# A change to a kernel

A Trainium2 kernel in Tile. Each change is traced through the code before it is run; then its result is given, and at the end why.

## The inputs

The reference program's inputs, by name, type and shape:

~~~text
x: float32 [4096, 64]
adj: float32 [4096, 4096]
L0_gnn_weight: float32 [64, 64]
L0_gnn_bias: float32 [64]
L1_gnn_W: float32 [64, 64]
L1_gnn_b: float32 [64]
L1_gnn_scale: float32 []
L1_gnn_Wq: float32 [64, 64]
L1_gnn_bq: float32 [64]
L1_gnn_scale_q: float32 []
L1_gnn_Wk: float32 [64, 64]
L1_gnn_bk: float32 [64]
L1_gnn_scale_k: float32 []
L1_gnn_att_bias: float32 []
L1_gnn_att_scale: float32 []
L2_gnn_W1: float32 [64, 64]
L2_gnn_wih1: float32 [192, 64]
L2_gnn_whh1: float32 [192, 64]
L2_gnn_bih1: float32 [192]
L2_gnn_bhh1: float32 [192]
L2_gnn_W2: float32 [64, 64]
L2_gnn_wih2: float32 [192, 64]
L2_gnn_whh2: float32 [192, 64]
L2_gnn_bih2: float32 [192]
L2_gnn_bhh2: float32 [192]
L3_gnn_W: float32 [64, 64]
~~~

## The kernel

This version passes the check below. Parts that the changes do not touch are left out, as marked.

~~~python
import math
from contextlib import ExitStack
import concourse.bass as bass
import concourse.tile as tile
from concourse import mybir
from concourse.masks import make_identity
from concourse._compat import with_exitstack
F32 = mybir.dt.float32
BF16 = mybir.dt.bfloat16
I32 = mybir.dt.int32
AF = mybir.ActivationFunctionType
ALU = mybir.AluOpType
AX = mybir.AxisListType
I16 = mybir.dt.int16
F8 = mybir.dt.float8e4
P = 128
D = 64
NH = 2
CW = 512
# ... lines 20 to 30 left out
def general_kernel(ctx: ExitStack, tc: tile.TileContext, t: dict, out: bass.AP):
    nc = tc.nc
    adjT = t["adjT"]
    N = adjT.shape[0]
    NB = N // P
# ... lines 36 to 38 left out
    const = ctx.enter_context(tc.tile_pool(name="const", bufs=1))
    keep = ctx.enter_context(tc.tile_pool(name="keep", bufs=1))
    adjp = ctx.enter_context(tc.tile_pool(name="adj", bufs=2))
# ... lines 42 to 45 left out
    accp = ctx.enter_context(tc.tile_pool(name="acc", bufs=1, space=bass.MemoryType.PSUM))
# ... lines 47 to 49 left out
    def load(name, shape, src):
        w = const.tile(shape, F32, name=name)
        nc.scalar.dma_start(w, src)
        return w
    def load_aug(name, w_src, b_src):
        w = const.tile([D + 1, w_src.shape[1]], F32, name=name)
        nc.scalar.dma_start(w[:D, :], w_src)
        nc.scalar.dma_start(w[D:D + 1, :], b_src)
        return w
    def load_scalar(name):
        s = t[name]
# ... lines 61 to 67 stand in the diff
        X.append(xh)
    ident = const.tile([P, P], F32, name="ident")
    make_identity(nc, ident)
    w0 = load("w0", [D, D], t["L0_w"])
    b0 = load("b0", [D, 1], t["L0_b"])
    w1 = load_aug("w1", t["L1_WT"], t["L1_b"])
# ... lines 74 to 80 left out
    w3 = load("w3", [D, D], t["L3_w"])
# ... lines 82 to 88 left out
    att_mul = const.tile([P, 1], F32, name="att_mul")
    nc.vector.reciprocal(att_mul, att_scale)
    nc.vector.tensor_scalar(att_mul, att_mul, 2.0, None, op0=ALU.mult)
    att_add = const.tile([P, 1], F32, name="att_add")
# ... lines 93 to 96 left out
    after = const.tile([P, P], F32, name="after")
    nc.vector.tensor_scalar(after, diff, 0.0, None, op0=ALU.is_gt)
# ... lines 99 to 106 left out
    def stat(name="st"):
        return small.tile([P, HB], F32, tag="st", name=name)
    def rows(s, w=D):
        return bcast(s[:, :, None], [P, HB, w])
    def sumsq(v, w=D):
        sq = nm_tile("sq")
# ... lines 113 to 124 left out
    def relu_ln(xh, dst):
        m = stat("mean")
        nc.vector.tensor_reduce(m, xh, AX.X, ALU.add)
        nc.vector.tensor_scalar(m, m, 1.0 / D, None, op0=ALU.mult)
        xc = nm_tile("xc")
        nc.vector.tensor_tensor(xc, xh, rows(m), ALU.subtract)
        v = sumsq(xc)
        nc.vector.tensor_scalar(v, v, 1.0 / D, LN_EPS, op0=ALU.mult, op1=ALU.add)
        nc.scalar.activation(v, v, AF.Sqrt)
        nc.vector.scalar_tensor_tensor(dst, xc, 0.0, rows(recip(v)), op0=ALU.max, op1=ALU.mult)
# ... lines 135 to 148 left out
    def fm_tile(name="fm", **kw):
        return feat.tile([D + 1, HN], F32, tag=kw.pop("tag", "fm"), name=name, **kw)
    def linear(fm, w, k):
        ps = wkp.tile([P, HB, D], F32, tag="wk", name="ps_l")
# ... lines 153 to 155 left out
    def to_nm(src, rows_in, slot, use):
        per = 1024 // slot
        for g in range(HB // per):
            ps = wkp.tile([P, per, slot], F32, tag="wk", name="ps_n")
            for j in range(per):
                b = g * per + j
                nc.tensor.transpose(ps[:, j, :rows_in], src[:rows_in, b * P:(b + 1) * P],
                                    ident[:rows_in, :rows_in])
            use(g * per, per, ps)
# ... lines 165 to 199 left out
    def evac_copy(m):
        def evac(h, accs):
            agg[h] = feat.tile([D + 2, HN], F32, tag="agg", name="agg", bufs=2)
            if m == D:
                nc.vector.memset(agg[h][D:D + 1, :], 1.0)
            for c in range(NCH):
                cols = slice(c * CW, (c + 1) * CW)
                if c % 2:
                    nc.vector.tensor_copy(agg[h][:m, cols], accs[c])
                else:
                    nc.scalar.activation(agg[h][:m, cols], accs[c], AF.Copy)
        return evac
    S = {}
    def s_tile(layer, h, w=D):
        s = keep.tile([P, HB, D + 2], F32, tag="S", name=f"S{layer}_{h}", bufs=4)
        S[layer, h] = s[:, :, :w]
# ... lines 216 to 218 left out
    def pre0(h):
        hn = nm_tile("h0")
        relu_ln(X[h], hn)
        fm = fm_tile("h0T")
        to_fm(hn, fm)
        nc.vector.tensor_copy(s_tile(0, h), linear(fm, w0, D))
    later = {}
    def weigh0(h, i, pair, s, a):
# ... lines 227 to 230 left out
        for j in (1, 0):
            first = i == 0 and j == 1
# ... lines 233 to 256 left out
        def add(g, n, ps):
            nc.vector.tensor_tensor(X[h][:, g:g + n, :], X[h][:, g:g + n, :], ps, ALU.add)
# ... lines 259 to 261 left out
    def lorentz(fm, w, es, dst, negate_time):
# ... lines 263 to 266 left out
        nc.vector.tensor_scalar(tm, tm, es, 1.1, op0=ALU.mult, op1=ALU.add)
        sq = sumsq(hs[:, :, 1:], D - 1)
# ... lines 269 to 276 left out
    def pre1(h):
        hn = nm_tile("h1")
        relu_ln(X[h], hn)
        fm = fm_tile("h1T")
# ... lines 281 to 314 left out
    def post1(h):
# ... lines 316 to 319 left out
        sq = nm_tile("sq1")
# ... lines 321 to 330 left out
    def source2(h, step, g, gT):
        G[step, h], GT[step, h] = g, gT
        to_fm(g, gT)
        nc.vector.tensor_copy(s_tile(2 + step, h), linear(gT, ggc_w[step][0], D))
# ... lines 335 to 338 left out
    def gates(h, step, dst):
        _, wih, whh = ggc_w[step]
# ... lines 341 to 362 left out
        g = nm_tile("g1", tag="g1", bufs=2)
# ... lines 364 to 375 left out
    def artanh(x):
        xc = stat("xc")
        nc.vector.tensor_scalar(xc, x, ARTANH_BOUND, None, op0=ALU.min)
# ... lines 379 to 381 left out
        nc.vector.scalar_tensor_tensor(q, xc, 1.0, q, op0=ALU.add, op1=ALU.mult)
# ... lines 383 to 390 left out
        nc.vector.scalar_tensor_tensor(p, p, 1.0, xc, op0=ALU.add, op1=ALU.mult)
        low = small.tile([P, HB], I32, tag="low", name="low", bufs=2)
        nc.vector.tensor_scalar(low, xc, 0.25, None, op0=ALU.is_lt)
# ... lines 394 to 402 left out
    def pre3(h):
        hn = nm_tile("h3")
        relu_ln(X[h], hn)
        fm = fm_tile("h3T")
# ... lines 407 to 418 left out
        g = recip(g)
        nc.vector.tensor_scalar(g, g, 2.0, None, op0=ALU.mult)
        s = s_tile(4, h, D + 2)
# ... lines 422 to 428 stand in the diff
        def take(g, n, ps):
            nc.scalar.activation(v[:, g:g + n, :], ps[:, :, :D], AF.Copy)
            nc.vector.tensor_copy(den[:, g:g + n], ps[:, :, D])
            nc.vector.tensor_copy(alpha[:, g:g + n], ps[:, :, D + 1])
        to_nm(agg[h], D + 2, P, take)
        sgn = stat("sgn")
# ... lines 435 to 462 left out
NQ = 4
QB = 8
CB = 4
ST = 6 * CB
W0 = float(2.0 ** 27)
ARTANH_POLY = (0.12665942141368103, 0.14198115009486945, 0.20001985304354072, 0.3333331767428446, 1.0000000001971052)
class Layout:
# ... lines 470 to 478 stand in the diff
    def __init__(self, e, dur, ins, outs, run, kinds=()):
        self.e, self.dur, self.ins, self.outs, self.run, self.kinds = e, dur, ins, outs, run, kinds
def names(*aps):
    return [a.tensor.name for a in aps if isinstance(a, bass.AP)]
class Weave:
    LAG = dict(P=0.4, D=0.08, A=0.08, G=0.1, S=3.0)
    def __init__(self):
        self.t = dict.fromkeys("PDAGS", 0.0)
        self.at, self.used = {}, {}
        self.banks = {1: [0.0] * 4, 2: [0.0] * 2}
        self.kind = {}
        self.work, self.back, self.width = [], [], 2
        self.late = 0.0
        self.quiet = False
        self.dma = 0.0
# ... lines 494 to 496 left out
    def ready(self, e, ins, outs=(), kinds=()):
# ... lines 498 to 502 left out
        for k in set(kinds):
            free = sorted(self.banks[k])
# ... lines 505 to 513 left out
    def take(self, kind, make):
        free = self.banks[kind]
# ... lines 516 to 518 left out
        ps = make()
        self.kind[ps.tensor.name] = kind
        return ps
    def free(self, ps):
        k = ps.tensor.name
        self.banks[self.kind.pop(k)].append(self.used[k][0])
    def land(self, k, dur):
        self.dma = max(self.dma, self.t["P"]) + dur
        self.at[k] = self.dma + 2.4, "S"
    def add(self, gen, back=False):
        piece = [gen, None]
        (self.back if back else self.work).append(piece)
        self.step(piece, None)
    def step(self, piece, result):
# ... lines 533 to 556 left out
    def wait(self, ins, outs):
        until = self.ready("P", ins, outs)
# ... lines 559 to 578 left out
    def force(self, back=False):
# ... lines 580 to 582 left out
    def until(self, key, done):
        while key not in done:
            self.force()
    def finish(self):
        while self.work:
            self.force()
TABLES = {AF.Sigmoid: 0, AF.Tanh: 0, AF.Ln: 1, AF.Exp: 2}
class Engine:
    def __init__(self, weave, e, real, later):
        self.weave, self.e, self.real, self.later = weave, e, real, later
    def cost(self, name, n):
        if self.e == "D":
            return max(0.19, 0.13 + 1.09e-3 * n)
        if self.e == "A":
            return 0.2 + 0.9e-3 * n
        return 0.25 + 2.2e-3 * n
    def __getattr__(self, name):
        fn, w = getattr(self.real, name), self.weave
        def call(*args, **kw):
            outs = names(args[0], kw.get("accum_out"))
            ins = names(*args[1:], *(v for k, v in kw.items() if k != "accum_out"))
            n = max(math.prod(a.shape[1:]) for a in args if isinstance(a, bass.AP))
# ... lines 605 to 607 left out
            def run():
                more = 0.0
                if name == "activation" and args[2] in TABLES:
                    more = 1.3 if w.table != TABLES[args[2]] else 0.0
                    w.table = TABLES[args[2]]
                w.book(self.e, dur + more, ins, outs)
                if name == "dma_start":
                    for k in outs:
                        w.land(k, 1.4 if "whole" in k else 0.8)
                return fn(*args, **kw)
# ... lines 618 to 624 left out
def fast_kernel(ctx: ExitStack, tc: tile.TileContext, t: dict, out: bass.AP, flag: bass.AP):
    nc = tc.nc
    adjT = t["adjT"]
    N = adjT.shape[0]
    NB = N // P
    L = Layout()
    const = ctx.enter_context(tc.tile_pool(name="fconst", bufs=1))
    b1p = ctx.enter_context(tc.tile_pool(name="fb1", bufs=8))
    b2p = ctx.enter_context(tc.tile_pool(name="fb2", bufs=20))
    b4p = ctx.enter_context(tc.tile_pool(name="fb4", bufs=6))
# ... lines 635 to 637 left out
    weave = Weave()
    free = weave.free
    def one(name):
        return weave.take(1, lambda: psp.tile([P, CW], F32, tag="one", name=name, bufs=4))
    def two(name):
        return weave.take(2, lambda: psp.tile([P, 2 * CW], F32, tag="two", name=name, bufs=2))
    def bank(kind, name):
        return one(name) if kind == 1 else two(name)[:, :CW]
    def b2(name, shape=(P, QB, D), dtype=F32):
        return b2p.tile(list(shape), dtype, tag="b2", name=name)
    def stat(name, n):
        return small.tile([P, ST], F32, tag="st", name=name)[:, :n]
    V, S_, G_, Y_ = (Engine(weave, e, real, False) for e, real in
# ... lines 651 to 666 stand in the diff
    ident = const.tile([P, P], F32, name="fident")
    make_identity(nc, ident)
    diff = b2("diff", (P, P))
    nc.gpsimd.iota(diff, pattern=[[-1, P]], base=0, channel_multiplier=1, allow_small_or_imprecise_dtypes=True)
    after = b2("after", (P, P))
    V.tensor_scalar(after, diff, 0.0, None, op0=ALU.is_gt)
    tri = const.tile([P, P], BF16, name="ftri")
    V.scalar_tensor_tensor(tri, ident, -MAX_NEIGH, after, op0=ALU.mult, op1=ALU.add)
# ... lines 675 to 696 stand in the diff
        r = stat("rc", v.shape[1])
        yield DV.reciprocal(r, v)
        return r
    def rsqrt(v):
        n = v.shape[1]
# ... lines 702 to 704 left out
        a, u, z = stat("nt", n), stat("nu", n), stat("ny", n)
# ... lines 706 to 708 left out
        yield DV.scalar_tensor_tensor(y, a, 5.0, y, op0=ALU.add, op1=ALU.mult)
        yield DV.tensor_tensor(a, y, y, ALU.mult)
# ... lines 711 to 722 stand in the diff
    def book_pe(o, lhsT, rhs, passes):
        k, m, n = lhsT.shape[0], math.prod(lhsT.shape[1:]), math.prod(rhs.shape[1:])
# ... lines 725 to 728 left out
        weave.book("P", dur + ((0.18 if passes == 4 else 0.115) if tiled != weave.tiled else 0.0), names(lhsT, rhs), names(o))
        weave.tiled = tiled
    def mm(o, lhsT, rhs, start=True, stop=True):
        weave.wait(names(lhsT, rhs), names(o))
        book_pe(o, lhsT, rhs, 4 if lhsT.dtype == F32 else 1)
        nc.tensor.matmul(o, lhsT, rhs, start=start, stop=stop, skip_group_check=True)
# ... lines 735 to 737 left out
    def PE(ins, run, dur, kinds=()):
        return Op("P", dur, names(*ins), (), run, kinds)
    def like(o, rhs):
        return o if len(rhs.shape) == 2 else o.rearrange("p (j n) -> p j n", n=rhs.shape[2])
    def transpose4(src, kind, dst):
        def run():
            ps = bank(kind, "ps_t")
            for j in range(4):
                turn4(ps[:, j * P:(j + 1) * P], src[:, 2 * j:2 * j + 2, :].rearrange("p t d -> p (t d)"))
            return ps
        ps = yield PE([src], run, 0.6, [kind])
        yield AC.activation(dst, ps, AF.Copy)
        free(ps)
    def linear4(fm, weights, kind):
        def run():
            ps = bank(kind, "ps_l")
            for j in range(4):
                mm(ps[:, j * P:(j + 1) * P], fm[:, j * P:(j + 1) * P], weights)
            return ps
# ... lines 757 to 795 stand in the diff
        def run():
            ps = bank(kind, "ps_n")
            for j in range(4):
                turn4(ps[:, j * P:(j + 1) * P], a[:, j * P:(j + 1) * P])
            return ps
        ps = yield PE([a], run, 0.7, [kind])
        return blocks(ps)
# ... lines 803 to 833 stand in the diff
            if j == 15:
                r = stat("odd", 1)
                yield DV.tensor_reduce(r, odd, AX.X, ALU.add)
                yield DV.tensor_tensor(odds, odds, r, ALU.add)
        def run():
            ps = two("flag_ps")
            mm(ps[:1, :1], odds, ones)
            return ps
# ... lines 842 to 870 stand in the diff
                return
            q, b, w0, w1 = waiting[0]
            if b == NB - 1:
                acc[q] = [one(f"acc{c}") for c in (0, 1)]
            for c in (0, 1):
                add_hm(acc[q], 0, b, c, w0[c], b == NB - 1)
            add_hm(acc[q], 0, b - 1, 0, w1[0], False)
            yield
            add_hm(acc[q], 0, b - 1, 1, w1[1], False)
            for i, wt in enumerate((w0, w1)):
                for c in (0, 1):
                    add_lo(acc[q], 0, b - i, c, wt[c], b - i == 0)
            waiting.pop(0)
# ... lines 884 to 896 stand in the diff
                w0 = turn(q, b)
                weave.draw()
                next(first, None)
                weave.draw()
                w1 = turn(q, b - 1)
                weave.draw()
# ... lines 903 to 914 stand in the diff
                        load1(0)
                        depth[0] = 2
            for x in cnt:
                free(x)
        begin1()
        while waiting:
            for _ in sums():
                weave.draw()
    x_spill = {}
# ... lines 924 to 931 stand in the diff
    S1, kT = {}, {}
    def lorentz(hs, e):
        n = len(hs) * QB
        tm, ss = stat("tm", n), stat("ss", n)
        for i, h in enumerate(hs):
            part = slice(i * QB, (i + 1) * QB)
            sq = b2("sq")[:, :, :D - 1]
            yield AC.activation(sq, h[:, :, 1:], AF.Square)
            yield AC.activation(tm[:, part], h[:, :, 0], AF.Sigmoid)
            yield DV.tensor_reduce(ss[:, part], sq, AX.X, ALU.add)
            yield DV.tensor_scalar(tm[:, part], tm[:, part], e[i], 0.1, op0=ALU.mult, op1=ALU.add)
        t2, f = stat("t2", n), stat("f", n)
        yield DV.scalar_tensor_tensor(t2, tm, 2.0, tm, op0=ALU.add, op1=ALU.mult)
# ... lines 945 to 951 left out
    def pre1(q, X):
# ... lines 953 to 956 left out
        fm = b2("h1T", (P, CW))
        yield from transpose4(h, 1, fm)
        hs = b2("hs")
        ps = yield from linear4(fm, w("w1"), 1)
        yield DV.tensor_tensor(hs, blocks(ps), w("b1")[:, None, :].to_broadcast([P, QB, D]), ALU.add)
# ... lines 962 to 965 left out
        fm = b2("hlT", (P, CW))
        yield from transpose4(S1[q], 1, fm)
        hk, hq = b2("hk"), b2("hq")
        for g in range(2):
            def run():
                ps = one("ps_kq")
                for j in range(2):
                    mm(ps[:, j * 2 * P:(j + 1) * 2 * P], fm[:, (2 * g + j) * P:(2 * g + j + 1) * P], w("wkq"))
                return ps
# ... lines 975 to 999 left out
    def weigh(q, i, c):
        kb = kT[i // 4][:, (i % 4) * P:(i % 4 + 1) * P]
        ps = two("score").rearrange("p (j n) -> p j n", j=2)
        for j in range(2):
            half = slice(j * D, (j + 1) * D)
            mm(ps[:, j, :], kb[half, :], qd[q][c][half, :])
        g = b4p.tile([P, 2, CW], F32, tag="b4", name="sig")
        S_.activation(g, ps, AF.Sigmoid, bias=att_add, scale=att_mul)
# ... lines 1008 to 1017 left out
    def stream1():
        acc, behind = [], []
        def add(c, q, i, gs):
            if i == 0:
                acc.append(one(f"acc{c}"))
            for j in range(2):
                b = 2 * i + j
                mm(acc[c][j * D:(j + 1) * D, :], S1[b // QB][:, b % QB, :], gs[c][:, j, :],
                   start=i == 0, stop=i == NB // 2 - 1)
# ... lines 1027 to 1051 left out
    X = {}
    def post1(q, acc, kind):
        a = yield from evac(acc)
        X[q] = b2(f"X{q}")
        yield SY.dma_start(flat(X[q]), x_spill[q])
        sup = b2("sup")
        ps = yield from to_nm(a, kind)
        sq = b2("sq")
        yield AC.activation(sq, ps, AF.Square)
        yield AC.activation(sup, ps, AF.Copy)
        free(ps)
        s = stat("space", QB)
        yield DV.tensor_reduce(s, sq[:, :, 1:], AX.X, ALU.add)
        yield DV.tensor_tensor(s, s, sq[:, :, 0], ALU.subtract)
        a = stat("abs", QB)
        yield DV.tensor_scalar(a, s, -1.0, 1e-8, op0=ALU.mult, op1=ALU.max)
        yield DV.tensor_tensor(s, s, a, ALU.max)
        r = yield from rsqrt(s)
        yield DV.tensor_tensor(sup, sup, rows(r), ALU.mult)
# ... lines 1071 to 1086 stand in the diff
        mx = [b2(f"mx{c}", (P, CW)) for c in (0, 1)]
        xT = b2("xT", (P, CW))
        g = g_spill[step, q]
        Y_.dma_start(mx[0][lo, :], g[lo, :])
        Y_.dma_start(mx[1][hi, :], g[hi, :])
        Y_.dma_start(xT, g)
        state[step, q] = mx, xT
    def sum2(acc, layer, q, bs):
# ... lines 1095 to 1111 left out
    def layer2(step, post):
        layer = 2 + step
        pieces = [range(k * QB, (k + 1) * QB) for k in range(NQ)]
        accs = {}
        for k, bs in enumerate(pieces[:-1]):
            weave.until((layer, k), DONE)
            for q in (0, 1):
                if k == 0:
                    accs[q] = [one(f"acc{c}") for c in (0, 1)]
# ... lines 1121 to 1126 stand in the diff
            for bs in pieces[-1:] if q < 2 else pieces:
                sum2(accs[q], layer, q, bs)
            if step and q == NQ - 1:
                weave.quiet = True
            take2(q, step, accs.pop(q))
            weave.add(post(q))
    def take2(q, step, acc):
        lo, hi = slice(0, D), slice(D, P)
        mx = state[step, q][0]
        mt = b2("mt", (P, CW))
        for c, (own, other) in enumerate(((lo, hi), (hi, lo))):
            S_.activation(mt[other, :], acc[c][own, :], AF.Copy)
# ... lines 1139 to 1149 stand in the diff
            o = ps[0][:, half * CW:(half + 1) * CW]
            for c in (0, 1):
                k = (4 * c + i) * D
                mm(o[lo if c == 0 else hi, :], gw[:, k:k + D], mx[c])
        yield PE(mx, lambda: gate(rz, 0, 0), 0.9, [2, 2])
        yield PE(mx, lambda: gate(ih, 1, 2), 0.9, [2])
        r = b2("r", (P, CW))
        yield AC.activation(r, rz[0][:, :CW], AF.Sigmoid, bias=gate_b[:, 2 * step:2 * step + 1])
        yield PE(mx, lambda: gate(ih, 0, 3), 0.9)
# ... lines 1159 to 1161 left out
        free(ih[0])
        z = b2("z", (P, CW))
        yield AC.activation(z, rz[0][:, CW:], AF.Sigmoid, bias=gate_b[:, 2 * step + 1:2 * step + 2])
        free(rz[0])
        yield AC.activation(r, r, AF.Tanh, bias=gb[:, 2:3])
        yield DV.tensor_tensor(xT, xT, r, ALU.subtract)
        yield DV.tensor_tensor(xT, xT, z, ALU.mult)
        yield DV.tensor_tensor(xT, xT, r, ALU.add)
        return xT
# ... lines 1171 to 1177 stand in the diff
        kind = 1 if q < NQ - 1 else 2
        def run():
            ps = bank(kind, "ps_o")
            for j in range(4):
                turn4(ps[:, j * P:(j + 1) * P], o[:, j * P:(j + 1) * P])
            return ps
        ps = yield PE([o], run, 0.6, [kind])
        yield DV.scalar_tensor_tensor(X[q], blocks(ps), 0.0, X[q], op0=ALU.max, op1=ALU.add)
        free(ps)
        yield from pre3(q, kind)
    def lengths(s):
        yield DV.tensor_scalar(s, s, NORM_EPS2, None, op0=ALU.max)
# ... lines 1190 to 1198 left out
    def artanh2(x, between=()):
        nb = x.shape[1]
        xc = stat("axc", nb)
        yield DV.tensor_scalar(xc, x, ARTANH_BOUND, None, op0=ALU.min)
# ... lines 1203 to 1205 left out
        yield DV.scalar_tensor_tensor(q, xc, 1.0, q, op0=ALU.add, op1=ALU.mult)
# ... lines 1207 to 1209 left out
        yield DV.tensor_scalar(low, xc, 0.25, None, op0=ALU.is_lt)
# ... lines 1211 to 1221 left out
    def pre3(q, kind):
        hn = b2("h3")
        yield from relu_ln(X[q], hn)
        fm = b2("h3T", (P, CW))
        yield from transpose4(hn, kind, fm)
        ps = yield from linear4(fm, w("w3"), kind)
# ... lines 1228 to 1230 left out
        ss = stat("ss", 2 * QB)
        for i, v in enumerate((hn, mx)):
            sq = b2("sq")
# ... lines 1234 to 1240 left out
        yield DV.scalar_tensor_tensor(a, a, 0.5, c, op0=ALU.mult, op1=ALU.mult)
        yield DV.tensor_scalar(a, a, TANH_CLAMP, None, op0=ALU.min)
# ... lines 1243 to 1248 left out
        yield DV.scalar_tensor_tensor(a, a, 2.0, mr, op0=ALU.mult, op1=ALU.mult)
# ... lines 1250 to 1252 left out
        for c in range(2):
            half = slice(c * CB, (c + 1) * CB)
# ... lines 1255 to 1257 left out
            S3[q, c] = b2(f"S3_{q}_{c}", (P, CB, W3), BF16)
            vs.append((v, S3[q, c]))
            nc.gpsimd.memset(S3[q, c][:, :, 3 * e:], 1.0)
        for v, s in vs:
            yield AC.activation(s[:, :, :e], v, AF.Copy)
        for v, s in vs:
            yield DV.tensor_tensor(v, v, s[:, :, :e], ALU.subtract)
        for v, s in vs:
            yield AC.activation(s[:, :, e:2 * e], v, AF.Copy)
# ... lines 1267 to 1273 stand in the diff
            v = [two("acc3")] if place > 1 else [one("acc3") for _ in range(2)]
            dst[u] = lo, [x.rearrange("p (k n) -> p k n", n=256) for x in v]
        start, v = dst[u]
        for d in range(CB):
            o = v[0][:, d, :W3] if len(v) == 1 else v[d // 2][:, d % 2, :W3]
            cols = slice((u % 2) * CW + d * P, (u % 2) * CW + (d + 1) * P)
            for b in range(lo, hi):
                mm(o, A8[u // 2][b // 2][:, b % 2, cols], S3[b // QB, b % QB // CB][:, b % CB, :],
# ... lines 1282 to 1284 left out
    def layer3():
        half = NB // 2
# ... lines 1287 to 1294 left out
        for lo, hi in ((0, 1), (1, 2), (2, 3), (3, 4)):
# ... lines 1296 to 1300 left out
        weave.quiet = False
# ... lines 1302 to 1309 left out
        while weave.back:
# ... lines 1311 to 1314 left out
    group = []
    def summed(u, parts3, alone=False):
        group.append((u, parts3))
# ... lines 1318 to 1324 stand in the diff
        alpha = stat("alpha", CB)
        at = 0
        for ps in dst.pop(u)[1]:
            k = ps.shape[1]
            o = n65[:, at:at + k, :]
            S_.activation(o, ps[:, :, :e], AF.Copy)
            S_.activation(alpha[:, at:at + k], ps[:, :, 3 * e], AF.Copy)
            V.tensor_tensor(o, o, ps[:, :, e:2 * e], ALU.add)
            V.tensor_tensor(o, o, ps[:, :, 2 * e:3 * e], ALU.add)
# ... lines 1334 to 1339 left out
    def post3(parts3):
        nb = CB * len(parts3)
        sgn, den, ss = stat("sgn", nb), stat("den", nb), stat("ss", 2 * nb)
        part = [slice(i * CB, (i + 1) * CB) for i in range(len(parts3))]
        vs = [n65[:, :, :D] for u, (n65, al) in parts3]
        for h, v, (u, (n65, al)) in zip(part, vs, parts3):
# ... lines 1346 to 1348 left out
            sq = b2("sq")
# ... lines 1350 to 1361 left out
        def between():
            yield DV.tensor_tensor(ratio, n[:, nb:], r[:, :nb], ALU.mult)
            for h, v in zip(part, vs):
                yield DV.scalar_tensor_tensor(v, v, 0.0, rows(r[:, nb:][:, h]), op0=ALU.max, op1=ALU.mult)
        a = yield from artanh2(t, between())
        for h, (u, (n65, al)) in zip(part, parts3):
            yield DV.scalar_tensor_tensor(a[:, h], a[:, h], 0.25, al, op0=ALU.mult, op1=ALU.mult)
        yield DV.scalar_tensor_tensor(a, a, ARTANH_MAX, ratio, op0=ALU.min, op1=ALU.mult)
        yield AC.activation(a, a, AF.Tanh)
        for h, v, (u, (n65, al)) in zip(part, vs, parts3):
            yield DV.tensor_tensor(v, v, rows(a[:, h]), ALU.mult)
# ... lines 1373 to 1391 stand in the diff
def pack_consts(given):
    import numpy as np
    L = Layout()
    c = np.zeros((P, L.n), np.float32)
    def put(name, a, r=0, col=0):
        a = np.asarray(a, np.float32)
        s = L.at[name].start + col
        c[r:r + a.shape[0], s:s + a.shape[1]] = a
    def diag(name, a):
        put(name, a)
        put(name, a, D, a.shape[1])
    diag("w0", given("L0_gnn_weight"))
    diag("w1", given("L1_gnn_W").T)
    diag("wkq", np.concatenate([given("L1_gnn_Wk").T, given("L1_gnn_Wq").T], 1))
# ... lines 1406 to 1426 stand in the diff
                put(f"gb{i}", np.concatenate([b, b]).reshape(P, 1), 0, 3 * j + g)
    return c
def kernel(**inputs):
    import numpy as np
    import concourse.bacc as bacc
    from concourse.bass_utils import run_bass_kernel_spmd
    def given(name):
        return np.asarray(inputs[name])
    def row(name):
        return given(name).reshape(1, -1)
# ... lines 1437 to 1443 stand in the diff
        "L1_WkT": transposed("L1_gnn_Wk"), "L1_bk": row("L1_gnn_bk"), "L1_scale_k": row("L1_gnn_scale_k"),
        "L1_att_bias": row("L1_gnn_att_bias"), "L1_att_scale": row("L1_gnn_att_scale"),
        "L3_w": given("L3_gnn_W"),
    }
    for i in (1, 2):
        host[f"L2_W{i}"] = given(f"L2_gnn_W{i}")
        for g in ("ih", "hh"):
            host[f"L2_w{g}{i}T"] = transposed(f"L2_gnn_w{g}{i}")
# ... lines 1452 to 1455 left out
    for name, a in host.items():
        arrays[f"in_{name}"] = np.ascontiguousarray(a)
        aps[name] = nc.dram_tensor(f"in_{name}", a.shape, mybir.dt.from_np(a.dtype), kind="ExternalInput").ap()
    out = nc.dram_tensor("out_x", host["x"].shape, F32, kind="ExternalOutput").ap()
    with tile.TileContext(nc) as tc:
        with tc.tile_pool(name="flag", bufs=1) as flagp:
            flag = flagp.tile([1, 1], I32, name="flag")
            others = fast_kernel(tc, aps, out, flag)
# ... lines 1464 to 1467 stand in the diff
~~~

## The check

Each version is built for the chip and then run in the instruction-level simulator with its race detector on. The run must end, and the outputs must be finite and agree with the reference within bounds. A version can fail by a data race, a semaphore race, a deadlock, NaN or inf, wrong values, a read of memory that it has not written, or a refusal by the build. The simulator fills memory that was never written with NaN and refuses most reads of bytes that still belong to an earlier tile. Tile gives a tile its slot at its first write; tiles of one tag take their slots in the order in which the code first writes them, while other ready work may be reordered; a deadlock over slots is found when the kernel is built.

## Change 1, to the kernel above

~~~diff
--- before.py
+++ after.py
@@ -61,7 +61,7 @@
         return load(name + "_c", [P, 1],
                     bass.AP(tensor=s.tensor, offset=s.offset, ap=[[0, P], [1, 1]]))
     X = []
-    x_nm = t["x"].rearrange("(b p) d -> p b d", p=P)
+    x_nm = t["x"]
     for h in range(NH):
         xh = keep.tile([P, HB, D], F32, name=f"X{h}")
         nc.sync.dma_start(xh, x_nm[:, h * HB:(h + 1) * HB, :])
@@ -422,7 +422,7 @@
         nc.vector.tensor_tensor(s[:, :, :D], mx, rows(g), ALU.mult)
         nc.vector.tensor_scalar(s[:, :, D], g, -1.0, None, op0=ALU.add)
         nc.vector.memset(s[:, :, D + 1], 1.0)
-    out_nm = out.rearrange("(b p) d -> p b d", p=P)
+    out_nm = out
     def post3(h):
         v = nm_tile("num")
         den, alpha = stat("den"), stat("alpha")
@@ -470,9 +470,9 @@
     def __init__(self):
         self.n = 0
         self.at = {}
-        for name, width in (("w0", 2 * D), ("w1", 2 * D), ("wkq", 4 * D), ("gw1", 2 * D), ("gw2", 2 * D),
-                            ("w3", 2 * D), ("b1", D), ("bkq", 2 * D), ("b0", 1), ("gb1", 6), ("gb2", 6),
-                            ("scales", 5), ("g1", 8 * D), ("g2", 8 * D)):
+        for name, width in (("w0", 2 * D), ("w1", 2 * D), ("wkq", 4 * D), ("w3", 2 * D), ("b0", D), ("b1", D),
+                            ("bkq", 2 * D), ("gb1", 6), ("gb2", 6), ("scales", 5),
+                            ("g1", 8 * D), ("g2", 8 * D), ("m1", 5 * D), ("m2", 5 * D)):
             self.at[name] = slice(self.n, self.n + width)
             self.n += width
 class Op:
@@ -651,16 +651,42 @@
                      (("D", nc.vector), ("A", nc.scalar), ("G", nc.gpsimd), ("S", nc.sync)))
     DV, AC, GP, SY = (Engine(weave, x.e, x.real, True) for x in (V, S_, G_, Y_))
     ctx.enter_context(tc.manual_schedule())
+    A8 = [[const.tile([P, 2, 2 * CW], F8, name=f"A{q}_{i}") for i in range(NB // 2)] for q in range(NQ)]
+    tiles = [(q, b) for q in range(NQ) for b in range(NB)[::-1]]
+    def direct(n):
+        return n < 2 or n % 4 == 3
+    whole, fresh = {}, []
+    def load0(n):
+        q, b = tiles[n]
+        a = adjT[b * P:(b + 1) * P, q * 2 * CW:(q + 1) * 2 * CW]
+        if direct(n):
+            whole[n] = b4p.tile([P, 2 * CW], F32, tag="b4", name="whole")
+            Y_.dma_start(whole[n], a)
+        else:
+            weave.land(A8[q][b // 2].tensor.name + "odd" * (b % 2), 1.45)
+            nc.gpsimd.dma_start(A8[q][b // 2][:, b % 2, :], a)
+    def cast0(n):
+        q, b = tiles[n]
+        a, o = whole.pop(n), A8[q][b // 2][:, b % 2, :]
+        if n < 2:
+            S_.activation(o[:, :CW], a[:, :CW], AF.Copy, saturate=False)
+            V.tensor_copy(o[:, CW:], a[:, CW:], saturate=False)
+        else:
+            S_.activation(o, a, AF.Copy, saturate=False)
+        fresh.append(a)
+        weave.at[o.tensor.name + "odd" * (b % 2)] = weave.at[o.tensor.name]
     W = const.tile([P, L.at["scales"].stop], F32, name="W")
-    x_nm = t["x"].rearrange("(b p) d -> p b d", p=P)
+    x_nm = t["x"]
     xq = {}
-    def load_x(q):
+    def load_x(q, eng):
         xq[q] = b2(f"x{q}")
-        Y_.dma_start(xq[q], x_nm[:, q * QB:(q + 1) * QB, :])
-        weave.at[xq[q].tensor.name] = 6.0 + 1.0 * (NQ - 1 - q), "S"
-    for q in range(NQ)[::-1]:
-        load_x(q)
-    S_.dma_start(W, t["consts"][:, :L.at["scales"].stop])
+        eng.dma_start(xq[q], x_nm[:, q * QB:(q + 1) * QB, :])
+    weave.dma = 0.5
+    load0(0)
+    load_x(3, Y_)
+    load0(1)
+    load_x(2, Y_)
+    load0(2)
     def w(name, a=0, b=None):
         s = L.at[name]
         return W[:, s.start + a:s.stop if b is None else s.start + b]
@@ -675,22 +701,25 @@
     upd = const.tile([P, P], BF16, name="fupd")
     V.tensor_scalar(upd, tri, -1.0, 1.0, op0=ALU.mult, op1=ALU.add)
     es = const.tile([P, 3], F32, name="es")
-    S_.activation(es, w("scales", 0, 3), AF.Exp)
     att_mul = const.tile([P, 1], F32, name="fatt_mul")
-    V.reciprocal(att_mul, w("scales", 4, 5))
-    V.tensor_scalar(att_mul, att_mul, 2.0, None, op0=ALU.mult)
     att_add = const.tile([P, 1], F32, name="fatt_add")
-    V.tensor_tensor(att_add, att_mul, w("scales", 3, 4), ALU.add)
     gate_b = const.tile([P, 4], F32, name="gate_b")
-    for i in (1, 2):
-        V.tensor_tensor(gate_b[:, 2 * i - 2:2 * i], w(f"gb{i}", 0, 2), w(f"gb{i}", 3, 5), ALU.add)
-    A8 = [[const.tile([P, 2, 2 * CW], F8, name=f"A{q}_{i}") for i in range(NB // 2)] for q in range(NQ)]
+    def constants():
+        yield AC.activation(es, w("scales", 0, 3), AF.Exp)
+        yield DV.reciprocal(att_mul, w("scales", 4, 5))
+        yield DV.tensor_scalar(att_mul, att_mul, 2.0, None, op0=ALU.mult)
+        yield DV.tensor_tensor(att_add, att_mul, w("scales", 3, 4), ALU.add)
+        for i in (1, 2):
+            yield DV.tensor_tensor(gate_b[:, 2 * i - 2:2 * i], w(f"gb{i}", 0, 2), w(f"gb{i}", 3, 5), ALU.add)
     def rows(s, width=D):
         return s[:, :, None].to_broadcast([P, s.shape[1], width])
-    def squares(v, nb=QB):
-        sq = b2("sq")[:, :nb, :v.shape[2]]
-        yield AC.activation(sq, v, AF.Square)
-        s = stat("ss", nb)
+    def squares(v, dve=False):
+        sq = b2("sq")[:, :v.shape[1], :v.shape[2]]
+        if dve:
+            yield DV.tensor_tensor(sq, v, v, ALU.mult)
+        else:
+            yield AC.activation(sq, v, AF.Square)
+        s = stat("ss", v.shape[1])
         yield DV.tensor_reduce(s, sq, AX.X, ALU.add)
         return s
     def recip(v):
@@ -711,12 +740,12 @@
         yield DV.scalar_tensor_tensor(a, a, -0.5 * (3.0 / 8.0) ** 3, v, op0=ALU.mult, op1=ALU.mult)
         yield DV.scalar_tensor_tensor(z, a, 1.5 * 3.0 / 8.0, y, op0=ALU.add, op1=ALU.mult)
         return z
-    def relu_ln(x, dst):
-        m = stat("mean", QB)
+    def relu_ln(x, dst, dve=False):
+        m = stat("mean", x.shape[1])
         yield DV.tensor_reduce(m, x, AX.X, ALU.add)
-        xc = b2("xc")
+        xc = b2("xc")[:, :x.shape[1]]
         yield DV.scalar_tensor_tensor(xc, rows(m), -1.0 / D, x, op0=ALU.mult, op1=ALU.add)
-        v = yield from squares(xc)
+        v = yield from squares(xc, dve)
         yield DV.tensor_scalar(v, v, 1.0 / D, LN_EPS, op0=ALU.mult, op1=ALU.add)
         r = yield from rsqrt(v)
         yield DV.scalar_tensor_tensor(dst, xc, 0.0, rows(r), op0=ALU.max, op1=ALU.mult)
@@ -757,39 +786,46 @@
         return (yield PE([fm], run, 0.9, [kind]))
     def flat(v):
         return v.rearrange("p b d -> p (b d)")
-    def split3(ps, scale, hm, lo):
-        yield AC.activation(hm[:, :, :D], ps, AF.Copy, scale=scale)
-        r = b2("rest")
+    def split3(ps, scale, hm, lo, psum=True, dve=False):
+        r = b2("rest")[:, :ps.shape[1]]
+        if dve:
+            yield DV.tensor_scalar(hm[:, :, :D], ps, scale, None, op0=ALU.mult)
+        else:
+            yield AC.activation(hm[:, :, :D], ps, AF.Copy, scale=scale)
         yield DV.scalar_tensor_tensor(r, ps, scale, hm[:, :, :D], op0=ALU.mult, op1=ALU.subtract)
-        free(ps)
-        yield AC.activation(hm[:, :, D:], r, AF.Copy)
+        if psum:
+            free(ps)
+        if dve:
+            yield DV.tensor_copy(hm[:, :, D:], r)
+        else:
+            yield AC.activation(hm[:, :, D:], r, AF.Copy)
         yield DV.tensor_tensor(lo, r, hm[:, :, D:], ALU.subtract)
     HM, LO = {}, {}
     DONE = set()
-    def parts(layer, q):
-        HM[layer, q] = b2(f"hm{layer}_{q}", (P, QB, 2 * D), BF16)
-        LO[layer, q] = b1p.tile([P, QB, D], BF16, tag="b1", name=f"lo{layer}_{q}")
-        return HM[layer, q], LO[layer, q]
+    def parts(layer, q, c=None):
+        key, n = ((layer, q), QB) if c is None else ((layer, q, c), CB)
+        HM[key] = b2(f"hm{layer}_{q}", (P, n, 2 * D), BF16)
+        LO[key] = b1p.tile([P, n, D], BF16, tag="b1", name=f"lo{layer}_{q}")
+        return HM[key], LO[key]
+    def source(layer, b):
+        key = layer, b // QB, b % QB // CB
+        return (key, b % CB) if key in HM else (key[:2], b % QB)
     def blocks(v):
         return v.rearrange("p (b d) -> p b d", d=D)
     def add_hm(acc, layer, b, c, rhs, first, last=False):
-        o = like(acc[c], rhs)
-        mm(o, HM[layer, b // QB][:, b % QB, :], rhs, start=first, stop=last)
+        key, i = source(layer, b)
+        mm(like(acc[c], rhs), HM[key][:, i, :], rhs, start=first, stop=last)
     def add_lo(acc, layer, b, c, rhs, last):
-        o = like(acc[c], rhs)[c * D:(c + 1) * D]
-        mm(o, LO[layer, b // QB][:, b % QB, :], rhs, start=False, stop=last)
-    def evac(acc, bias=None):
+        key, i = source(layer, b)
+        mm(like(acc[c], rhs)[c * D:(c + 1) * D], LO[key][:, i, :], rhs, start=False, stop=last)
+    def evac(acc):
         lo, hi = slice(0, D), slice(D, P)
         a, mt = b2("agg", (P, CW)), b2("mt", (P, CW))
         sides = ((lo, hi), (hi, lo))
         for ps, (own, other) in zip(acc, sides):
             yield AC.activation(mt[own, :], ps[other, :], AF.Copy)
         for ps, (own, other) in zip(acc, sides):
-            if bias is None:
-                yield DV.tensor_tensor(a[own, :], ps[own, :], mt[own, :], ALU.add)
-            else:
-                yield DV.scalar_tensor_tensor(a[own, :], ps[own, :], bias[own, :], mt[own, :],
-                                              op0=ALU.add, op1=ALU.add)
+            yield DV.tensor_tensor(a[own, :], ps[own, :], mt[own, :], ALU.add)
             free(ps)
         return a
     def to_nm(a, kind):
@@ -803,31 +839,31 @@
     def a8(q, b):
         v = A8[q][b // 2][:, b % 2, :].rearrange("p (j c n) -> p c j n", c=2, n=P)
         return lambda c: v[:, c]
-    def pre0(q):
-        h = b2("h0")
-        yield from relu_ln(xq[q], h)
-        fm = b2("h0T", (P, CW))
-        yield from transpose4(h, 1, fm)
-        yield from split3(blocks((yield from linear4(fm, w("w0"), 1))), W0, *parts(0, q))
-        DONE.add((0, q))
+    def pre0(q, c=None):
+        x = xq[q] if c is None else xq[q][:, c * CB:(c + 1) * CB]
+        h = b2("h0")[:, :x.shape[1]]
+        dve = q > 1
+        yield from relu_ln(x, h, dve)
+        yield from split3(h, W0, *parts(0, q, c), psum=False, dve=dve)
+        DONE.add((0, q) if c is None else (0, q, c))
     ones = const.tile([P, 1], F32, name="fones")
     V.memset(ones, 1.0)
     odd = const.tile([P, 16], F32, name="odd")
     odds = const.tile([P, 1], F32, name="odds")
     V.memset(odds, 0.0)
     V.memset(odd, 0.0)
-    lead = [13]
-    depth = [5]
+    lead = [13.0]
+    depth = [2]
     def checks():
-        todo = [(b, c) for c in range(NQ) for b in range(NB)]
+        todo = [(b, q) for n, (q, b) in enumerate(tiles) if not direct(n)]
         loaded, n = [], 0
-        while todo or loaded:
-            while todo and len(loaded) < depth[0] and not (loaded and weave.dma > weave.t["P"] + lead[0]):
+        while todo or loaded or fresh:
+            while (todo and len(loaded) < depth[0]
+                   and not (weave.dma > weave.t["P"] + lead[0] and (loaded or fresh))):
                 b, c = todo.pop(0)
-                a = b4p.tile([P, 2 * CW], F32, tag="b4", name="whole")
-                Y_.dma_start(a, adjT[b * P:(b + 1) * P, c * 2 * CW:(c + 1) * 2 * CW])
-                loaded.append(a)
-            a, j = loaded.pop(0), n % 16
+                loaded.append(b4p.tile([P, 2 * CW], F32, tag="b4", name="whole"))
+                Y_.dma_start(loaded[-1], adjT[b * P:(b + 1) * P, c * 2 * CW:(c + 1) * 2 * CW])
+            a, j = (fresh or loaded).pop(0), n % 16
             n += 1
             yield DV.scalar_tensor_tensor(a, a, 0.0, a, op0=ALU.not_equal, op1=ALU.not_equal,
                                           accum_out=odd[:, j:j + 1])
@@ -842,29 +878,29 @@
         ps = yield PE([odds], run, 0.3, [2])
         yield DV.tensor_copy(flag, ps[:1, :1])
         free(ps)
-    tiles = [(q, b) for q in range(NQ) for b in range(NB)[::-1]]
-    def load0(n):
-        if n < len(tiles):
-            q, b = tiles[n]
-            weave.land(A8[q][b // 2].tensor.name, 1.45)
-            nc.gpsimd.dma_start(A8[q][b // 2][:, b % 2, :], adjT[b * P:(b + 1) * P, q * 2 * CW:(q + 1) * 2 * CW])
     def stream0():
         cols = [slice(c * CW, (c + 1) * CW) for c in (0, 1)]
         cnt, acc, waiting = [], {}, []
         def turn(q, b):
             n = q * NB + NB - 1 - b
             a = a8(q, b)
+            weave.at[A8[q][b // 2].tensor.name] = weave.at[A8[q][b // 2].tensor.name + "odd" * (b % 2)]
             wt = b2("w", (P, 2 * CW), I16)
             for c in (0, 1):
                 if b < NB - 1:
                     before = a8(q, b + 1)(c)
                     mm(like(cnt[c], before), upd, before, start=False, stop=False)
                 mm(like(cnt[c], a(c)), tri, a(c), start=b == NB - 1, stop=b == 0)
-                if c == 0 or b % 2 == 0:
+                if c == 0 or b % 2 == 0 or n < 12:
                     S_.activation(wt[:, cols[c]], cnt[c], AF.Relu, scale=-128.0)
                 else:
                     V.tensor_scalar(wt[:, cols[c]], cnt[c], -128.0, 0.0, op0=ALU.mult, op1=ALU.max)
-            load0(n + 12)
+            if n + 12 < len(tiles) and not direct(n + 12):
+                load0(n + 12)
+            if n + 8 < len(tiles) and direct(n + 8):
+                load0(n + 8)
+            if n + 2 in whole:
+                cast0(n + 2)
             return [wt[:, x].bitcast(BF16) for x in cols]
         def sums():
             if not waiting:
@@ -884,13 +920,13 @@
             if b == 1:
                 weave.add(post0(q, acc.pop(q)))
         def here(item):
-            part = 0, item[1] // QB
+            part = source(0, item[1])[0]
             return part in DONE and weave.ready("P", names(LO[part])) <= weave.t["P"]
         for q in range(NQ):
             cnt[:] = [two(f"cnt{c}")[:, :CW] for c in (0, 1)]
             for b in range(1, NB, 2)[::-1]:
                 if len(waiting) > 3:
-                    weave.until((0, waiting[0][1] // QB), DONE)
+                    weave.until(source(0, waiting[0][1])[0], DONE)
                 first = second = iter(())
                 if waiting and (len(waiting) > 3 or here(waiting[0])):
                     first = second = sums()
@@ -903,12 +939,17 @@
                 next(second, None)
                 weave.draw()
                 waiting.append((q, b, w0, w1))
+                if q == 0 and b in (NB - 1, NB - 3):
+                    load_x((b - NB + 3) // 2, S_)
+                    weave.add(pre0((b - NB + 3) // 2))
+                if q == 0 and b == NB - 9:
+                    S_.dma_start(W, t["consts"][:, :L.at["scales"].stop])
+                    weave.add(constants())
                 if len(waiting) > 2 and here(waiting[0]):
                     for _ in sums():
                         weave.draw()
                 if b == NB // 2 + 1:
-                    xq[q] = b2(f"x{q}")
-                    Y_.dma_start(xq[q], x_nm[:, q * QB:(q + 1) * QB, :])
+                    load_x(q, Y_)
                     if q == 0:
                         weave.add(checks(), back=True)
                     if q == NQ - 1:
@@ -924,8 +965,9 @@
     q_spill = {}
     def post0(q, acc):
         X = xq.pop(q)
-        a = yield from evac(acc, w("b0"))
-        ps = yield from to_nm(a, 1)
+        yield DV.tensor_tensor(X, X, w("b0")[:, None, :].to_broadcast([P, QB, D]), ALU.add)
+        a = yield from evac(acc)
+        ps = blocks((yield from linear4(a, w("w0"), 1)))
         yield DV.tensor_tensor(X, X, ps, ALU.add)
         free(ps)
         yield from pre1(q, X)
@@ -1071,16 +1113,16 @@
         yield DV.tensor_tensor(X[q], X[q], sup, ALU.add)
         g = b2("g0")
         yield from relu_ln(X[q], g)
+        yield from split3(g, 1.0, *parts(2, q), psum=False)
+        DONE.add((2, q))
         gT = b2("gT", (P, CW))
         yield from transpose4(g, kind, gT)
-        yield from source2(q, 0, gT, kind)
+        yield from spill2(q, 0, gT)
     g_spill = {}
-    def source2(q, step, gT, kind):
+    def spill2(q, step, gT):
         g_spill[step, q] = dram.tile([P, CW], F32, name=f"gs{step}_{q}")
         yield AC.dma_start(g_spill[step, q], gT)
-        ps = yield from linear4(gT, w(f"gw{step + 1}"), kind)
-        yield from split3(blocks(ps), 1.0, *parts(2 + step, q))
-        DONE.add((2 + step, q))
+        DONE.add(("spill", step, q))
     state = {}
     def load2(step, q):
         lo, hi = slice(0, D), slice(D, P)
@@ -1121,6 +1163,7 @@
                 sum2(accs[q], layer, q, bs)
         weave.until((layer, NQ - 1), DONE)
         for q in range(NQ):
+            weave.until(("spill", step, q), DONE)
             load2(step, q)
             if q > 1:
                 accs[q] = [one(f"acc{c}") for c in (0, 1)]
@@ -1139,11 +1182,29 @@
         for c, (own, other) in enumerate(((lo, hi), (hi, lo))):
             V.tensor_tensor(mx[c][other, :], acc[c][other, :], mt[other, :], ALU.add)
             free(acc[c])
+    gate_w = []
+    def load_gates(step):
+        g, m = b2(f"g{step}", (P, 8 * D)), b2(f"m{step}", (P, 5 * D))
+        gate_w.append(g)
+        Y_.dma_start(g, t["consts"][:, L.at[f"g{step + 1}"]])
+        Y_.dma_start(m, t["consts"][:, L.at[f"m{step + 1}"]])
+        def run():
+            ps = two("ps_g")
+            mm(ps[:, :3 * D], m[:, :2 * D], m[:, 2 * D:])
+            return ps
+        ps = yield PE([m], run, 0.4, [2])
+        for c, half in enumerate((slice(D, P), slice(0, D))):
+            o = g[half, 4 * c * D:(4 * c + 4) * D]
+            yield AC.activation(o[:, :2 * D], ps[half, :2 * D], AF.Copy)
+            yield AC.activation(o[:, 3 * D:], ps[half, 2 * D:3 * D], AF.Copy)
+        free(ps)
+        DONE.add(("gates", step))
     def gates(q, step):
         lo, hi = slice(0, D), slice(D, P)
         mx, xT = state.pop((step, q))
         gw, gb = gate_w[step], w(f"gb{step + 1}")
         rz, ih = [None], [None]
+        assert ("gates", step) in DONE
         def gate(ps, half, i):
             if ps[0] is None:
                 ps[0] = two("rz" if ps is rz else "ih")
@@ -1171,7 +1232,10 @@
     def post2a(q):
         x = yield from gates(q, 0)
         yield AC.activation(x, x, AF.Relu)
-        yield from source2(q, 1, x, 1 if q < NQ - 1 else 2)
+        ps = yield from to_nm(x, 1 if q < NQ - 1 else 2)
+        yield from split3(ps, 1.0, *parts(3, q))
+        DONE.add((3, q))
+        yield from spill2(q, 1, x)
     def post2b(q):
         o = yield from gates(q, 1)
         DONE.add(("gates", q))
@@ -1267,7 +1331,7 @@
         for v, s in vs:
             yield DV.tensor_tensor(s[:, :, 2 * e:3 * e], v, s[:, :, e:2 * e], ALU.subtract)
         DONE.add((4, q))
-    out_nm = out.rearrange("(b p) d -> p b d", p=P)
+    out_nm = out
     dst = {}
     def sum3(u, place, lo, hi):
         if u not in dst:
@@ -1318,7 +1382,7 @@
         if alone or len(group) == 3:
             weave.add(post3(group[:]))
             group.clear()
-    out_nm = out.rearrange("(b p) d -> p b d", p=P)
+    out_nm = out
     def take3(u, more=None):
         e = D + 1
         n65 = b2("n65", (P, CB, e))
@@ -1373,19 +1437,20 @@
             x = X[u // 2][:, (u % 2) * CB:(u % 2 + 1) * CB, :]
             yield DV.tensor_tensor(x, x, v, ALU.add)
             yield SY.dma_start(out_nm[:, u * CB:(u + 1) * CB, :], x)
-    weave.dma = 5.2
-    for n in range(12):
-        load0(n)
-    for q in range(NQ)[::-1]:
-        weave.add(pre0(q))
+    for n in range(3, 12):
+        if n < 8 or not direct(n):
+            load0(n)
+    for n in range(2):
+        cast0(n)
+    for c in (1, 0):
+        weave.add(pre0(NQ - 1, c))
+    weave.add(pre0(NQ - 2))
     stream0()
     lead[0] = math.inf
     stream1()
     depth[0] = 4
-    gate_w = []
     for step in range(2):
-        gate_w.append(b2(f"g{step}", (P, 8 * D)))
-        Y_.dma_start(gate_w[step], t["consts"][:, L.at[f"g{step + 1}"]])
+        weave.add(load_gates(step))
         layer2(step, post2b if step else post2a)
     others = layer3()
     return others
@@ -1406,21 +1471,16 @@
     diag("w3", given("L3_gnn_W"))
     put("b1", np.broadcast_to(given("L1_gnn_b"), (P, D)))
     put("bkq", np.broadcast_to(np.concatenate([given("L1_gnn_bk"), given("L1_gnn_bq")]), (P, 2 * D)))
-    for r in (0, D):
-        put("b0", given("L0_gnn_bias").reshape(D, 1), r)
+    put("b0", np.broadcast_to(given("L0_gnn_bias"), (P, D)))
     for i, name in enumerate(("scale", "scale_q", "scale_k", "att_bias", "att_scale")):
         put("scales", np.broadcast_to(given("L1_gnn_" + name).reshape(1, 1), (P, 1)), 0, i)
     for i in (1, 2):
-        diag(f"gw{i}", given(f"L2_gnn_W{i}"))
+        wt = given(f"L2_gnn_W{i}").T
         ih, hh = given(f"L2_gnn_wih{i}").T, given(f"L2_gnn_whh{i}").T
+        put(f"m{i}", np.concatenate([wt, wt, ih], 1))
         for par in range(2):
-            x, m = (0, D) if par == 0 else (D, 0)
-            for g, (wm, wx) in enumerate(((0, 0), (1, 1), (None, 2), (2, None))):
-                col = (4 * par + g) * D
-                if wm is not None:
-                    put(f"g{i}", ih[:, wm * D:(wm + 1) * D], m, col)
-                if wx is not None:
-                    put(f"g{i}", hh[:, wx * D:(wx + 1) * D], x, col)
+            for g in range(3):
+                put(f"g{i}", hh[:, g * D:(g + 1) * D], par * D, (4 * par + g) * D)
         for j, name in enumerate(("bih", "bhh")):
             for g in range(3):
                 b = given(f"L2_gnn_{name}{i}")[g * D:(g + 1) * D]
@@ -1437,7 +1497,7 @@
     def transposed(name):
         return np.ascontiguousarray(given(name).T)
     host = {
-        "x": given("x"), "adjT": transposed("adj"),
+        "x": np.ascontiguousarray(given("x").reshape(-1, P, D).transpose(1, 0, 2)), "adjT": transposed("adj"),
         "L0_w": given("L0_gnn_weight"), "L0_b": given("L0_gnn_bias").reshape(-1, 1),
         "L1_WT": transposed("L1_gnn_W"), "L1_b": row("L1_gnn_b"), "L1_scale": row("L1_gnn_scale"),
         "L1_WqT": transposed("L1_gnn_Wq"), "L1_bq": row("L1_gnn_bq"), "L1_scale_q": row("L1_gnn_scale_q"),
@@ -1464,4 +1524,4 @@
             with tc.If(others > 0):
                 general_kernel(tc, aps, out)
     r = run_bass_kernel_spmd(nc, [arrays], core_ids=[0])
-    return r.results[0]["out_x"]
+    return r.results[0]["out_x"].transpose(1, 0, 2).reshape(-1, D)
~~~

### Trace

1. The hunks in order.
- `general_kernel`: `x_nm` and `out_nm` lose their rearrange; the host passes `x` as `[P, NB, D]` and transposes the output back.
- `Layout`: `gw1`/`gw2` go, `b0` widens to D, `m1`/`m2` (5D) arrive.
- `A8` moves up. New `direct` and `cast0`, and `load0` moved up with a direct branch: direct tiles arrive as F32 in tag `b4` (`bufs=6`) on the sync queue and are cast to F8. The load of `W` is deferred.
- `constants()` becomes a generator.
- `squares`, `relu_ln`, `split3`, `parts`, `source`: DVE variants, half tiles of CB blocks, SBUF sources. `evac` loses its bias.
- `pre0` splits `h` itself. `checks` consumes `fresh` first, `depth` 2.
- `turn` issues loads at n+12 and n+8 and casts at n+2. `stream0` loads x1, x0 and `W` late.
- `post0` applies `b0` and `w0` after the sum. `spill2`, `load_gates` (tag `two`, tag `b2`), `post2a`, the prologue and `pack_consts` follow.

2. Constants. NB = NQ·QB = 32, and `n = q*NB + NB-1-b`. The pair loop runs b = 31, 29, …, 1. `(b - NB + 3) // 2` gives 1 at b=31 and 0 at b=29, so x1 and x0 are loaded; x3 and x2 come from the prologue. `NB - 9` = 23 is odd and is reached, so `W` is written at q=0. Its first printed readers are `constants()`, added on the next line, and `post0`, added after b=1. Both follow the write.

3. Is every `A8` half written? Non-direct tiles: 2 and 4, 5, 6, 8, 9, 10 in the prologue, n ≥ 12 by `load0(n + 12)`. Direct tiles: 0, 1, 3, 7 in the prologue, 11, 15, …, 127 by `load0(n + 8)`. Casts: 0 and 1 in the prologue, the rest at turn n−2. All 128 are covered, each before its turn. Whether `saturate=False` is an accepted argument, the Trainium skill does not say.

4. Layer 0 arithmetic. `to_nm` and `transpose4` turn the same four 128-column groups, so `a` from `evac` has the layout that `linear4` takes as `fm`. With the block-diagonal `w0` it returns (A·h)·W, equal to A·(h·W). The bias joins `X` once through the broadcast row. `split3` on SBUF has both inputs starting at partition 0 and skips `free`. The values agree up to rounding.

5. Gate weights. `m[:, :2*D]` holds Wᵀ twice in rows 0–63 with zeros below, and `m[:, 2*D:]` holds `ih`. The matmul gives W·ih on all 128 partitions, 192 fp32 columns, inside one bank. The old packing put `ih` gates 0, 1 in column groups 0, 1 and gate 2 in group 3, rows D:P for par 0 and 0:D for par 1. The copies `o[:, :2 * D]` and `o[:, 3 * D:]` with halves `slice(D, P), slice(0, D)` land exactly there. The `hh` parts sit in groups 0–2 at row `par * D`, as before. `DONE.add(("gates", step))` shares keys 0 and 1 with `DONE.add(("gates", q))` in `post2b`; the drawing that decides the `assert` is left out.

6. When is a `b4` slot released? `cast0` ends with `fresh.append(a)`, and the last access of `a` is the in-place `scalar_tensor_tensor` in `checks`. `checks` is added only under `b == NB // 2 + 1` with q=0, that is b=17, after turns 14 and 15. The `b4` first writes before that point are:
- prologue: tiles 0, 1, 3, 7 (four slots);
- turn 3: tile 11; turn 7: tile 15 (six slots, the pool is full);
- turn 11: tile 19, the seventh; turn 15: tile 23, the eighth.
No check has been written yet, so nothing is released. Tile 19 needs one release and tile 23 a second. Both releases come from DVE instructions that the code writes later. The passing version kept at most five loaded tiles in six slots, each released by a check written before the next overflow.

7. Does the wait close on its own? The sync queue holds load 19, load 23, then `load_x(0, Y_)` at b=17, which is the first write of a `b2` tile. Tiles of one tag are first written in code order, so the next `b2` tile comes after it. That tile is `wt = b2("w", …)` of turn 16 (b=15) or a tile of a pending piece. At turn 16, c=1, b is odd and n ≥ 12, so `V.tensor_scalar(wt[:, cols[1]], …)` runs on DVE. The Trainium skill, PSUM — Partial Sum Buffer, states that the VectorE queue is strict FIFO. `weave.add(checks(), back=True)` only steps the generator to its first yield. Between that line and `w0 = turn(q, b)` the printed code has no `weave.draw()`; `weave.wait` inside `mm` and the `until` could emit work. Unless two checks are emitted there, the chain is: DVE write of `wt` waits for x0, x0 sits behind load 23, load 23 waits for the second check, and that check is behind the `wt` write on DVE. The kernel runs under `tc.manual_schedule()`, whose purpose in this code is the order that `Weave` emits. The bodies of `wait` and `draw` are left out.

8. The pressure continues past that point. The first step of `checks` may load two more `b4` tiles, and turn 19 adds tile 27, the eleventh, needing five releases before its cast at turn 25. `cast0(19)` at turn 17 also blocks ScalarE until the first check has run. `Weave.banks` models only PSUM kinds 1 and 2; no printed line counts `b4` slots.

9. Remaining places. `checks` sees 94 reloads and 34 fresh tiles, 128 in all, so `j == 15` falls on the last one and `odd` is fully folded. `b1` now holds five `lo` tiles for layer 0 in eight slots. `m` is 1280 bytes, under the 2048 of the `b2` slot. `load2` is preceded by `until(("spill", step, q))`, so `g_spill` exists and is written first. `source` returns the half key only once `parts(0, 3, c)` has run; its first use in `until` comes after eight turns.

10. Weighing. The arithmetic, layouts and first writes hold (steps 2–5, 9). The overflow of tag `b4` is certain in code order: eight tiles for six slots before any releasing instruction. It resolves only if two checks reach DVE ahead of turn 16's write, by unseen drawing. The `assert`, the key clash and `saturate` are possible faults resting on omitted lines and rank lower. The forecast is a deadlock over slots, reported when the kernel is built.

Verdict before the run: it deadlocks (chance of passing: 33 in 100).

### Result

The version deadlocked.

~~~text
DeadlockException: Deadlock detected!
Tile whole_431 (needed by I-432, InstDMACopy from kernel.py::617) is waiting for a slot of tag 'b4' of pool 'fb4' (bufs=6); all of that tag's slots are held by whole_146, whole_150, whole_181, whole_186, whole_265, whole_350.
If the tiles on a line above must be live at the same time, raise bufs= for their tag or give some of them another tag.
  line 1520, in kernel: with tile.TileContext(nc) as tc:
~~~

## Trying a fix

Step 6 found this: `whole_431` is tile 19, and the six holders in tag `b4` of pool `fb4` (bufs=6) are tiles 0, 1, 3, 7, 11 and 15. `fresh.append(a)` leaves each release to `checks`; checking inside `cast0` releases it in code order at every turn.

~~~diff
--- before.py
+++ after.py
@@ -656,5 +656,5 @@
     def direct(n):
         return n < 2 or n % 4 == 3
-    whole, fresh = {}, []
+    whole = {}
     def load0(n):
         q, b = tiles[n]
@@ -674,5 +674,7 @@
         else:
             S_.activation(o, a, AF.Copy, saturate=False)
-        fresh.append(a)
+        j = n if n < 2 else 2 + n // 4
+        V.scalar_tensor_tensor(a, a, 0.0, a, op0=ALU.not_equal, op1=ALU.not_equal,
+                               accum_out=early[:, j:j + 1])
         weave.at[o.tensor.name + "odd" * (b % 2)] = weave.at[o.tensor.name]
     W = const.tile([P, L.at["scales"].stop], F32, name="W")
@@ -853,4 +855,6 @@
     V.memset(odds, 0.0)
     V.memset(odd, 0.0)
+    early = const.tile([P, 2 + len(tiles) // 4], F32, name="early")
+    V.memset(early, 0.0)
     lead = [13.0]
     depth = [2]
@@ -858,18 +862,22 @@
         todo = [(b, q) for n, (q, b) in enumerate(tiles) if not direct(n)]
         loaded, n = [], 0
-        while todo or loaded or fresh:
+        while todo or loaded:
             while (todo and len(loaded) < depth[0]
-                   and not (weave.dma > weave.t["P"] + lead[0] and (loaded or fresh))):
+                   and not (weave.dma > weave.t["P"] + lead[0] and loaded)):
                 b, c = todo.pop(0)
                 loaded.append(b4p.tile([P, 2 * CW], F32, tag="b4", name="whole"))
                 Y_.dma_start(loaded[-1], adjT[b * P:(b + 1) * P, c * 2 * CW:(c + 1) * 2 * CW])
-            a, j = (fresh or loaded).pop(0), n % 16
+            a, j = loaded.pop(0), n % 16
             n += 1
             yield DV.scalar_tensor_tensor(a, a, 0.0, a, op0=ALU.not_equal, op1=ALU.not_equal,
                                           accum_out=odd[:, j:j + 1])
-            if j == 15:
+            if j == 15 or not (todo or loaded):
                 r = stat("odd", 1)
-                yield DV.tensor_reduce(r, odd, AX.X, ALU.add)
+                yield DV.tensor_reduce(r, odd[:, :j + 1], AX.X, ALU.add)
                 yield DV.tensor_tensor(odds, odds, r, ALU.add)
+        assert not whole
+        r = stat("odd", 1)
+        yield DV.tensor_reduce(r, early, AX.X, ALU.add)
+        yield DV.tensor_tensor(odds, odds, r, ALU.add)
         def run():
             ps = two("flag_ps")
~~~

A direct tile now lives from turn n−8 to turn n−2, so at most two overlap after the prologue. With two reloads of `checks` that makes four of six slots. The 34 direct results have their own columns, and the 94 reloads end in a partial fold of 14. `early` adds 136 bytes. The new `assert not whole` needs `checks` to end after the last cast. Pressure on tag `b2`, the shared `gates` keys and `saturate` remain possible hidden faults. Chance of passing: 66 in 100.

The patched version passed the check.

The pass confirms that checking direct tiles in `cast0` clears the slot deadlock, and that `assert not whole` held; the patched version was not run on a chip. "at every turn" is false: `if n + 2 in whole:` releases at turns 1, 5, 9 and so on. The patch cures the fault and gives up deferring 34 checks to `Weave`. Adding `checks` earlier, with fewer direct tiles, would be another way.

## Why change 1 failed

The rule is that once all slots of a tag are taken, the next first write needs a release that does not itself wait for that write. Releases that stand before it in code order serve; a later one serves only if neither it nor the work it must follow waits for that write. It comes from slots being given at the first write and freed after the last access. Before the change `checks` loaded its own `b4` tiles, at most `depth = [5]`, so none was held before that generator existed.

On a chip. The build stops while the instructions are being ordered, so no program exists and nothing reaches a chip.

The trace in hindsight. Step 6 decided it, and its count holds. One detail in it is wrong but harmless: `cast0` does not end with `fresh.append(a)`, since a `weave.at` line follows. Step 7 ran its chain through load 23 and the second check; the message stops earlier, at the seventh tile. Its edge through x0, resting on the left-out `wait` and `draw`, stays unconfirmed. The patched version keeps `assert ("gates", step) in DONE`, the shared `"gates"` keys and `saturate=False`, so none of them fails this check.

To carry over. When a change gives a pooled tile a later second reader, as `fresh` does for `checks`, count the first writes of that tag, in code order, up to the point where that reader is first emitted, subtract the releases already written, and compare the result with `bufs`. Where it is larger, the later release has to be able to run without the write that waits for a slot.
